# A change to a kernel

A Trainium2 kernel in raw Bass. Each change is traced through the code before it is run; then its result is given, and at the end why.

## The inputs

The reference program's inputs, by name, type and shape:

~~~text
L0_attn_x: float32 [4, 2048, 256]
L0_attn_in_proj_w: float32 [1024, 256]
L0_attn_conv_w: float32 [512, 1, 4]
L0_attn_conv_b: float32 [512]
L0_attn_x_proj_w: float32 [96, 512]
L0_attn_dt_proj_w: float32 [512, 64]
L0_attn_dt_proj_b: float32 [512]
L0_attn_A_log: float32 [512, 16]
L0_attn_out_proj_w: float32 [256, 512]
L0_ffn_Wg_DN: float32 [256, 8]
L0_ffn_Wl1_ND2H: float32 [8, 256, 1024]
L0_ffn_Wl2_NHD: float32 [8, 512, 256]
L0_c: float32 [4, 256]
L0_wmod: float32 [256, 1536]
~~~

## The kernel

This version passes the check below. Parts that the changes do not touch are left out, as marked.

~~~python
from contextlib import ExitStack
import concourse.bass as bass
from concourse import mybir
F32 = mybir.dt.float32
I32 = mybir.dt.int32
ALU = mybir.AluOpType
ACT = mybir.ActivationFunctionType
AX_X = mybir.AxisListType.X
P = 128
BATCH, SEQ, D = 4, 2048, 256
DI, DT_RANK, STATE, KCONV = 512, 64, 16, 4
NEXP, H = 8, 512
NR = NEXP - 1
T = 512
NCHUNK = BATCH * SEQ // T
CPB = SEQ // T
TT = T // P
KD = D // P
KI = DI // P
DS = 32
NSET = DI // DS
NF = P // DS
NG = STATE // NF
SPC = P // DS
RING = 8
ABANK = 4
NBANK = 3
EPS = 1e-5
BIG = 3.4028234e38
NTILE = BATCH * SEQ // P
SLOT_TILES = NTILE + NR - 1
PROJ = DT_RANK + 2 * STATE
EMPTY = 1 << 20
def hold(eng, sem, value, held):
    eng.wait_ge(sem, value)
    eng.sem_inc(held, 1)
def setup_program(nc, ins, t, mod2_dram, gb_dram):
    with ExitStack() as ctx:
        sem = lambda n: ctx.enter_context(nc.semaphore(n))
        cT = ctx.enter_context(nc.sbuf_tensor("cT", [P, KD, BATCH], F32))
        cs = ctx.enter_context(nc.sbuf_tensor("cs", [P, KD, BATCH], F32))
        csb = ctx.enter_context(nc.sbuf_tensor("csb", [P, BATCH, KD, P], F32))
        wmod = ctx.enter_context(nc.sbuf_tensor("wmod", [P, KD, 6 * D], F32))
        rows = ctx.enter_context(nc.sbuf_tensor("rows", [P, 4, D], F32))
        mod2 = ctx.enter_context(nc.sbuf_tensor("mod2", [P, 3, BATCH, D], F32))
        pos = ctx.enter_context(nc.sbuf_tensor("posm", [P, 2, D], F32))
        pc = ctx.enter_context(nc.psum_tensor("pc", [P, 2 * KD, BATCH], F32))
        pr = ctx.enter_context(nc.psum_tensor("pr", [P, 2, 2, D], F32))
# ... lines 49 to 54 left out
        def _(sp):
            sp.dma_start(cT[:], ins["c"]).then_inc(c_loaded, 16)
            sp.dma_start(wmod[:], ins["wmod"].rearrange("(k p) n -> p k n", p=P)).then_inc(c_loaded, 16)
            sp.dma_start(t["a"][:], ins["a_cols"]).then_inc(a_loaded, 16)
            sp.dma_start(t["cw"][:], ins["conv_w"]).then_inc(w_loaded, 16)
            sp.dma_start(t["cb"][:], ins["conv_b"]).then_inc(w_loaded, 16)
            sp.dma_start(t["dtb"][:], ins["dt_b"]).then_inc(w_loaded, 16)
            sp.dma_start(t["w_in"][:], ins["w_in"].rearrange("(k p) n -> p k n", p=P)).then_inc(w_loaded, 16)
            sp.dma_start(t["w_x"][:], ins["w_x"].rearrange("(k p) n -> p k n", p=P)).then_inc(w_loaded, 16)
            sp.dma_start(t["w_dt"][:], ins["w_dt"]).then_inc(w_loaded, 16)
            sp.dma_start(t["w_out"][:], ins["w_out"].rearrange("(k p) n -> p k n", p=P)).then_inc(w_loaded, 16)
            sp.wait_ge(w_loaded, 7 * 16)
            sp.wait_ge(rows_step, 5 * BATCH)
            sp.dma_start(mod2_dram, mod2[:]).then_inc(mod2_stored, 16)
            sp.dma_start(gb_dram.rearrange("(o b) d -> o b d", o=1), mod2[0:1, 2]).then_inc(mod2_stored, 16)
            sp.wait_ge(mod2_stored, 32)
        @block.gpsimd
        def _(pool):
            nc.gpsimd.memset(t["ident"][:], 0.0).then_inc(zeroed, 1)
            nc.gpsimd.memset(t["gather"][:], 0.0).then_inc(zeroed, 1)
            nc.gpsimd.memset(t["limits"][:, :, 0], BIG).then_inc(zeroed, 1)
            nc.gpsimd.memset(t["limits"][:, :, 1], -BIG).then_inc(zeroed, 1)
            nc.gpsimd.memset(t["mhalf"][:], -0.5).then_inc(zeroed, 1)
            nc.gpsimd.memset(t["state"][:], 0.0).then_inc(zeroed, 1)
            nc.gpsimd.memset(t["xpad"][:, :, 0:KCONV - 1], 0.0).then_inc(zeroed, 1)
            pool.wait_ge(zeroed, 7)
            nc.gpsimd.affine_select(out=t["ident"][:], in_=t["ident"][:], compare_op=ALU.not_equal, fill=1.0,
                                    base=0, pattern=[[-1, P]], channel_multiplier=1).then_inc(selectors, 1)
            nc.gpsimd.memset(t["limits"][:, 0:NCHUNK + 1:CPB, :], 0.0).then_inc(selectors, 1)
            for a in range(NF):
                nc.gpsimd.affine_select(out=t["gather"][:], in_=t["gather"][:], compare_op=ALU.not_equal, fill=1.0,
                                        base=-DS * a, pattern=[[-1, DS]], channel_multiplier=1).then_inc(selectors, 1)
                pool.wait_ge(selectors, 3 + a)
        @block.scalar
        def _(act):
            act.wait_ge(c_loaded, 2 * 16)
            nc.scalar.activation(cs[:], cT[:], ACT.Silu).then_inc(c_silu, 1)
            act.wait_ge(a_loaded, 16)
            nc.scalar.activation(t["a"][:], t["a"][:], ACT.Exp).then_inc(a_exp, 1)
        @block.vector
        def _(dve):
            dve.wait_ge(c_silu, 1)
            for b in range(BATCH):
                for kc in range(KD):
                    last = nc.vector.tensor_copy(csb[:, b, kc, :], cs[:, kc, b:b + 1].to_broadcast([P, P]))
            last.then_inc(c_spread, 1)
            dve.wait_ge(a_exp, 1)
            nc.vector.tensor_scalar(t["a"][:], t["a"][:], -1.0, None, ALU.mult)
            dve.wait_ge(selectors, 1)
            dve.wait_ge(w_loaded, 7 * 16)
            for j in range(KI):
                for k in range(KCONV):
                    nc.vector.tensor_scalar(t["w_conv"][:, j, k, :], t["ident"][:], t["cw"][:, j, k:k + 1], None, ALU.mult)
            dve.wait_ge(cols_ready, 1)
            nc.vector.tensor_copy(t["sa"][:], pc[:, 0:KD, :])
            nc.vector.tensor_scalar(t["ca"][:], pc[:, KD:2 * KD, :], 1.0, None, ALU.add).then_inc(cols_kept, 1)
            step = 0
            for b in range(BATCH):
                dve.wait_ge(row_ready, b + 1)
                nc.vector.tensor_copy(rows[:, 0:2, :], pr[:, 0, :, :]).then_inc(rows_step, 1)
                nc.vector.tensor_copy(mod2[:, 1, b, :], pr[:, 1, 0, :])
                nc.vector.tensor_scalar(mod2[:, 0, b, :], pr[:, 1, 1, :], 1.0, None, ALU.add).then_inc(row_kept, 1)
                dve.wait_ge(rows_step, step + 1)
                nc.vector.tensor_scalar(pos[:], rows[:, 0:2, :], 0.0, None, ALU.is_ge)
                nc.vector.tensor_scalar(rows[:, 2:4, :], rows[:, 0:2, :], -1.0, None, ALU.mult).then_inc(rows_step, 1)
                dve.wait_ge(rows_step, step + 2)
                nc.vector.tensor_tensor(rows[:, 2:4, :], rows[:, 2:4, :], rows[:, 0:2, :], ALU.max)
                nc.vector.tensor_scalar(pos[:], pos[:], 2.0, -1.0, ALU.mult, ALU.add).then_inc(rows_step, 1)
                dve.wait_ge(rows_step, step + 3)
                nc.vector.tensor_scalar(rows[:, 2:4, :], rows[:, 2:4, :], 0.25, None, ALU.max).then_inc(rows_step, 1)
                dve.wait_ge(rows_step, step + 4)
                nc.vector.tensor_tensor(t["ga"][:, b, :], rows[:, 2, :], pos[:, 0, :], ALU.mult)
                nc.vector.tensor_tensor(mod2[:, 2, b, :], rows[:, 3, :], pos[:, 1, :], ALU.mult).then_inc(rows_step, 1)
                step += 5
                dve.wait_ge(rows_step, step)
        @block.tensor
        def _(pe):
            pe.wait_ge(c_loaded, 2 * 16)
            pe.wait_ge(c_silu, 1)
            for n in range(2 * KD):
                for kc in range(KD):
                    last = nc.tensor.matmul(pc[:, n, :], wmod[:, kc, n * P:(n + 1) * P], cs[:, kc, :],
                                            start=(kc == 0), stop=(kc == KD - 1))
            last.then_inc(cols_ready, 1)
            pe.wait_ge(c_spread, 1)
            for b in range(BATCH):
                if b:
                    pe.wait_ge(row_kept, b)
                for n, part in enumerate((2, 5, 3, 4)):
                    for kc in range(KD):
                        last = nc.tensor.matmul(pr[:, n // 2, n % 2, :], csb[:, b, kc, :], wmod[:, kc, part * D:(part + 1) * D],
                                                start=(kc == 0), stop=(kc == KD - 1))
                last.then_inc(row_ready, 1)
def mamba_program(nc, ins, t, bc_dram, x1_dram):
    x_in = ins["x"].rearrange("(c t p) d -> c p t d", t=TT, p=P)
    x1_out = x1_dram.rearrange("(c t p) d -> c p t d", t=TT, p=P)
    with ExitStack() as ctx:
        sem = lambda n: ctx.enter_context(nc.semaphore(n))
        sb = lambda n, s: ctx.enter_context(nc.sbuf_tensor(n, s, F32))
        ps = lambda n, s: ctx.enter_context(nc.psum_tensor(n, s, F32))
        xin = sb("xin", [P, TT, D])
        hT = xin[:].rearrange("p t d -> p (t d)").rearrange("p (k t) -> p k t", k=KD)
        stats, mv, var, rstd = sb("stats", [P, TT, 6]), sb("mv", [P, TT, 2]), sb("var", [P, TT]), sb("rstd", [P, TT])
        xpad, us = t["xpad"], sb("us", [P, KI, T])
        res = sb("res", [P, 2, KI, T])
        xdbl_gy = sb("xdbl_gy", [P, T])
        xdbl, gy = xdbl_gy[0:PROJ, :], xdbl_gy[:].rearrange("p (h d) -> p h d", h=2)
        delta, xres = sb("delta", [P, KI, T]), sb("xres", [P, TT, D])
        du = us
        d_rep, u_rep = sb("d_rep", [P, 2, KI, T]), sb("u_rep", [P, 2, KI, T])
        relu = u_rep[:, 0]
        b_rep, c_rep = sb("b_rep", [P, 2, NG * T]), sb("c_rep", [P, 2, NG * T])
        hs = sb("hs", [P, RING, NG, T])
        state, bound = t["state"], sb("bound", [P, 2])
        banks = [ps(f"bank{i}", [P, T]) for i in range(NBANK)]
        y_ps = ps("y_ps", [P, T])
        dA = ps("dA", [P, ABANK, T])
        x_loaded, var_ready, rstd_ready, xn_ready = sem("x_loaded"), sem("var_ready"), sem("rstd_ready"), sem("xn_ready")
        ln_step, hT_ready = sem("ln_step"), sem("hT_ready")
        turned, xs_made, res_made, conv_made = sem("turned"), sem("xs_made"), sem("res_made"), sem("conv_made")
        xdbl_made, dt_made, out_made = sem("xdbl_made"), sem("dt_made"), sem("out_made")
        halo_ready = sem("halo_ready")
        xs_ready, us_pre, us_ready, res_pre, res_ready = sem("xs_ready"), sem("us_pre"), sem("us_ready"), sem("res_pre"), sem("res_ready")
        xdbl_ready, bc_kept, bc_loaded = sem("xdbl_ready"), sem("bc_kept"), sem("bc_loaded")
        sp_step, relu_ready, log_ready, delta_ready, du_ready = sem("sp_step"), sem("relu_ready"), sem("log_ready"), sem("delta_ready"), sem("du_ready")
        drep_loaded, urep_loaded = [sem("drep_loaded0"), sem("drep_loaded1")], [sem("urep_loaded0"), sem("urep_loaded1")]
        da_ready = sem("da_ready")
        dbu_done, scan_done, state_saved, hc_ready = sem("dbu_done"), sem("scan_done"), sem("state_saved"), sem("hc_ready")
        y_ready, yg_ready, gy_ready = sem("y_ready"), sem("yg_ready"), sem("gy_ready")
        held, bound_set = sem("held"), sem("bound_set")
        xres_loaded, x1_ready, x1_stored = sem("xres_loaded"), sem("x1_ready"), sem("x1_stored")
        block = ctx.enter_context(nc.Block())
        front = ([("T", k) for k in range(KD)] + [("XS", j) for j in range(KI)] + [("RS", 0), ("RS", 1)]
                 + [("CV", j) for j in range(KI)] + [("XP", 0), ("RS", 2), ("RS", 3)] + [("DT", j) for j in range(KI)])
        back = [("OP", 0), ("OP", 1)]
        bank_of = {g: i % NBANK for i, g in enumerate(front)} | {g: i + 1 for i, g in enumerate(back)}
        plan = {2: [("T", 0), ("T", 1)], 3: [("XS", 0), ("XS", 1)], 4: [("XS", 2), ("OP", 0)], 5: [("XS", 3), ("OP", 1)],
                6: [("RS", 0)], 7: [("RS", 1)], 8: [("CV", 0)], 9: [("CV", 1), ("CV", 2)], 10: [("CV", 3)],
                11: [("XP", 0), ("RS", 2)], 12: [("RS", 3), ("DT", 0), ("DT", 1)], 13: [("DT", 2), ("DT", 3)]}
        order = [g for s in range(NSET) for g in plan.get(s, [])]
        SUM_AT = 2
        SILU_AT, LOG_AT, DELTA_AT = 10, 13, 14
        made = {"T": turned, "XS": xs_made, "RS": res_made, "CV": conv_made, "XP": xdbl_made, "DT": dt_made, "OP": out_made}
        kept = {"T": hT_ready, "XS": xs_ready, "RS": res_pre, "CV": us_pre, "XP": xdbl_ready, "DT": relu_ready, "OP": gy_ready}
        many = {"T": KD, "XS": KI, "RS": KI, "CV": KI, "XP": 1, "DT": KI, "OP": 2}
        def chunk_of(g, c):
            return 0 if c is None else c + 1 if g in front else c - 1
        def count(g, c):
            return many[g[0]] * chunk_of(g, c) + g[1] + 1
        def take_bank(pe, g, c):
            same = lambda x: bank_of[x] == bank_of[g]
            is_there = lambda x, b: x in front if isinstance(b, int) and b == 0 else x in back if isinstance(b, int) and b >= NCHUNK - 1 else True
            if c is None:
                before = [(x, None) for x in front[:front.index(g)] if same(x)]
            else:
                ahead = back[:back.index(g)] if isinstance(c, int) and c == NCHUNK else order[:order.index(g)]
                before = [(x, c) for x in ahead if same(x) and is_there(x, c)]
                if not before:
                    earlier = c - 1 if not (isinstance(c, int) and c == 0) else None
                    seq = front if earlier is None else order
                    before = [(x, earlier) for x in seq if same(x) and (earlier is None or is_there(x, earlier))]
                    if not before:
                        before = [(x, c - 2) for x in order if same(x)]
            if before:
                x, b = before[-1]
                pe.wait_ge(kept[x[0]], count(x, b))
            return banks[bank_of[g]]
        def read_bank(eng, g, c):
            eng.wait_ge(made[g[0]], count(g, c))
            return banks[bank_of[g]]
        def bodies(eng, body):
            body(0, 0, False, True)
            with eng.Fori(1, NCHUNK - 2, 2) as c:
                body(c, 1, True, True)
                body(c + 1, 0, True, True)
            body(NCHUNK - 1, 1, True, False)
        @block.sync
        def _(sp):
            def load_x(f):
                sp.dma_start(xin[:], x_in[f]).then_inc(x_loaded, 16)
            def spread_bc(f, par):
                sp.wait_ge(xdbl_ready, f + 1)
                sp.dma_start(bc_dram, xdbl[DT_RANK:PROJ, :]).then_inc(bc_kept, 16)
                hold(sp, bc_kept, 16 * f + 16, held)
                if not isinstance(f, int) or f >= 2:
                    sp.wait_ge(dbu_done, NSET * (f - 1))
                    sp.wait_ge(hc_ready, NSET * (f - 1))
                for n, rep in enumerate((b_rep, c_rep)):
                    for nf in range(NF):
                        r = n * STATE + nf * NG
                        sp.dma_start(rep[DS * nf:DS * nf + DS, par, :],
                                     bc_dram[r:r + NG, :].rearrange("n t -> (n t)").partition_broadcast(DS)).then_inc(bc_loaded, 16)
            pair = lambda c, q: [(d_rep, delta, delta_ready, da_ready, drep_loaded),
                                 (u_rep, du, du_ready, dbu_done, urep_loaded)]
            def replicate(c, q):
                for rep, rows, ready, used, sems in pair(c, q):
                    hold(sp, ready, c + 1, held)
                    if not (isinstance(c, int) and c == 0 and q < 2):
                        hold(sp, used, (NG if used is da_ready else 1) * (NSET * c + KI * (q - 1)), held)
                    for nf in range(NF):
                        sp.dma_start(rep[DS * nf:DS * nf + DS, q % 2], rows[DS * q:DS * q + DS, :, :]).then_inc(sems[q % 2], 16)
            def body(c, par, back_, front_, first=False, load=True):
                replicate(c, 1)
                if back_:
                    if not first:
                        hold(sp, x1_stored, 16 * (c - 1), held)
                    sp.dma_start(xres[:], x_in[c - 1]).then_inc(xres_loaded, 16)
                replicate(c, 2)
                replicate(c, 3)
                if back_:
                    hold(sp, x1_ready, 2 * c, held)
                    sp.dma_start(x1_out[c - 1], xres[:]).then_inc(x1_stored, 16)
                if front_:
                    if load:
                        hold(sp, res_made, KI * (c + 2), held)
                        sp.dma_start(xin[:], x_in[c + 2]).then_inc(x_loaded, 16)
                    spread_bc(c + 1, 1 - par)
                    replicate(c + 1, 0)
            load_x(0)
            sp.wait_ge(res_made, KI)
            load_x(1)
            spread_bc(0, 0)
            replicate(0, 0)
            body(0, 0, False, True)
            body(1, 1, True, True, first=True)
            with sp.Fori(2, NCHUNK - 3, 2) as c:
                body(c, 0, True, True)
                body(c + 1, 1, True, True)
            body(NCHUNK - 2, 0, True, True, load=False)
            body(NCHUNK - 1, 1, True, False)
            sp.wait_ge(x1_stored, 16 * (NCHUNK - 1))
            sp.dma_start(xres[:], x_in[NCHUNK - 1]).then_inc(xres_loaded, 16)
            sp.wait_ge(x1_ready, 2 * NCHUNK)
            sp.dma_start(x1_out[NCHUNK - 1], xres[:]).then_inc(x1_stored, 16)
            sp.wait_ge(x1_stored, 16 * NCHUNK)
        @block.tensor
        def _(pe):
            def group(g, c, f, par=0):
                kind, j = g
                ps_ = take_bank(pe, g, c)
                if kind == "T":
                    if j == 0:
                        pe.wait_ge(xn_ready, f + 1)
                    for tt in range(TT):
                        last = nc.tensor.transpose(ps_[:, tt * P:(tt + 1) * P], xin[:, tt, j * P:(j + 1) * P], t["ident"][:])
                elif kind in ("XS", "RS"):
                    col = j * P + (DI if kind == "RS" else 0)
                    pe.wait_ge(hT_ready, KD * f + KD)
                    for k in range(KD):
                        last = nc.tensor.matmul(ps_[:, :], t["w_in"][:, k, col:col + P], hT[:, k, :], start=(k == 0), stop=(k == KD - 1))
                elif kind == "CV":
                    pe.wait_ge(xs_ready, KI * f + j + 1)
                    for k in range(KCONV):
                        last = nc.tensor.matmul(ps_[:, :], t["w_conv"][:, j, k, :], xpad[:, j, k:k + T], start=(k == 0), stop=(k == KCONV - 1))
                elif kind == "XP":
                    pe.wait_ge(us_ready, f + 1)
                    for k in range(KI):
                        last = nc.tensor.matmul(ps_[0:PROJ, :], t["w_x"][:, k, :], us[:, k, :], start=(k == 0), stop=(k == KI - 1))
                elif kind == "DT":
                    pe.wait_ge(xdbl_ready, f + 1)
                    last = nc.tensor.matmul(ps_[:, :], t["w_dt"][:, j * P:(j + 1) * P], xdbl[0:DT_RANK, :], start=True, stop=True)
                elif kind == "OP":
                    pe.wait_ge(yg_ready, KI * c)
                    for h in range(2):
                        for k in range(KI):
                            tt = 2 * j + h
                            last = nc.tensor.matmul(ps_[:, h * D:(h + 1) * D], res[:, 1 - par, k, tt * P:(tt + 1) * P], t["w_out"][:, k, :],
                                                    start=(k == 0), stop=(k == KI - 1))
                last.then_inc(made[kind], 1)
            def sum_states(c, j):
                pe.wait_ge(hc_ready, NSET * c + SPC * (j + 1))
                if not (isinstance(c, int) and c == 0 and j == 0):
                    pe.wait_ge(yg_ready, KI * c + j)
                for g in range(NG):
                    for q in range(SPC):
                        last = nc.tensor.matmul(y_ps[DS * q:DS * q + DS, :], t["gather"][:], hs[:, (SPC * j + q) % RING, g, :],
                                                start=(g == 0), stop=(g == NG - 1), skip_group_check=True,
                                                tile_position=(0, DS * q))
                last.then_inc(y_ready, 1)
            def body(c, par, back_, front_):
                for s in range(NSET):
                    for g in plan.get(s, []):
                        if front_ if g in front else back_:
                            group(g, c, c + 1, par)
                    if s == SUM_AT and back_:
                        sum_states(c - 1, KI - 1)
                    if s > SPC and s % SPC == SUM_AT:
                        sum_states(c, s // SPC - 1)
            for g in front:
                group(g, None, 0)
            bodies(pe, body)
            sum_states(NCHUNK - 1, KI - 1)
            for g in back:
                group(g, NCHUNK, None, 0)
        @block.scalar
        def _(act):
            def group(g, c, f, half, first=False):
                kind, j = g
                if kind == "OP":
                    return
                ps_ = read_bank(act, g, c)
                b = f // CPB
                if kind == "T":
                    if j == 0:
                        act.wait_ge(turned, KD * (f + 1))
                    nc.scalar.activation(hT[:, j, :], ps_[:, :], ACT.Identity, scale=t["ca"][:, j, bass.ds(b, 1)],
                                         bias=t["sa"][:, j, bass.ds(b, 1)]).then_inc(hT_ready, 1)
                elif kind == "XS":
                    if j == 0 and not first:
                        act.wait_ge(halo_ready, f)
                    nc.scalar.activation(xpad[:, j, KCONV - 1:], ps_[:, :], ACT.Copy).then_inc(xs_ready, 1)
                elif kind == "RS":
                    if j == 0 and not first and not (isinstance(f, int) and f == 1):
                        act.wait_ge(out_made, 2 * (f - 1))
                    nc.scalar.activation(res[:, half, j, :], ps_[:, :], ACT.Copy).then_inc(res_pre, 1)
                elif kind == "CV":
                    if j == 0 and not first:
                        for n in range(2):
                            act.wait_ge(urep_loaded[n], 16 * NF * 2 * f)
                    nc.scalar.activation(us[:, j, :], ps_[:, :], ACT.Identity, bias=t["cb"][:, j:j + 1]).then_inc(us_pre, 1)
                elif kind == "XP":
                    if not first:
                        act.wait_ge(dt_made, KI * f)
# ... lines 378 to 380 left out
                    nc.scalar.activation(xdbl[:, :], ps_[0:PROJ, :], ACT.Copy).then_inc(xdbl_ready, 1)
                elif kind == "DT":
                    n = KI * f + j
                    if j == 0 and not first:
# ... lines 385 to 391 left out
            def logs(f):
                act.wait_ge(sp_step, 2 * KI * f + 2 * KI)
                nc.scalar.activation(delta[:], delta[:], ACT.Ln, bias=1.0).then_inc(log_ready, 1)
# ... lines 395 to 409 left out
            def body(c, par, back_, front_):
                for s in range(NSET):
                    exps(c, s)
                    if s == 0:
                        silu_res(c, par)
                    if front_:
                        for g in plan.get(s, []):
                            group(g, c, c + 1, 1 - par)
                        if s == SILU_AT:
                            silu_u(c + 1)
                        if s == LOG_AT:
                            logs(c + 1)
            for g in front:
                if g == ("XP", 0):
                    silu_u(0)
                group(g, None, 0, 0, first=True)
            logs(0)
            bodies(act, body)
        @block.vector
        def _(dve):
# ... lines 430 to 485 left out
            def residual(c, j):
                g = ("OP", j)
                ps_ = read_bank(dve, g, c)
                if j == 0:
# ... lines 490 to 496 left out
            def body(c, par, back_, front_):
                states_in(c, 0, par)
                for s in range(NSET):
                    if (s + 1) % KI:
                        states_in(c, s + 1, par)
                    scan_set(c, s)
                    if (s + 1) % KI == 0 and s + 1 < NSET:
                        states_in(c, s + 1, par)
                    if front_:
                        if s == 0:
                            layernorm(c + 1)
                            halo(c + 1)
                        if s == 1:
                            normalize(c + 1)
                    if back_ and s == 3:
                        gate_y(c - 1, SPC - 1, 1 - par)
                    if back_ and s in (6, 7):
                        residual(c, s - 6)
                    if s > SPC and s % SPC == 3:
                        gate_y(c, s // SPC - 1, par)
                    if front_ and s == DELTA_AT:
                        deltas(c + 1)
            layernorm(0)
            normalize(0)
            deltas(0)
            bodies(dve, body)
            gate_y(NCHUNK - 1, KI - 1, 1)
            residual(NCHUNK, 0)
            residual(NCHUNK, 1)
        @block.gpsimd
        def _(pool):
            def rsqrt(f):
                pool.wait_ge(var_ready, f + 1)
                nc.gpsimd.tensor_tensor(rstd[:], var[:], t["mhalf"][:, 0:TT], ALU.pow).then_inc(rstd_ready, 1)
            def body(c, par, back_, front_):
                if not (isinstance(c, int) and c == 0):
                    pool.wait_ge(state_saved, NSET * c)
                nc.gpsimd.tensor_copy(bound[:], t["limits"][:, c + 1, :]).then_inc(bound_set, 1)
                pool.wait_ge(bound_set, c + 1)
                for s in range(NSET):
                    n = NSET * c + s
                    slot = s % RING
                    hold(pool, scan_done, NG * (n + 1), held)
                    nc.gpsimd.tensor_scalar(state[:, NG * s:NG * s + NG], hs[:, slot, :, T - 1], bound[:, 0:1], bound[:, 1:2], ALU.min, ALU.max).then_inc(state_saved, 1)
                    if s == 0:
                        pool.wait_ge(bc_loaded, 16 * 2 * NF * (c + 1))
                    pool.wait_ge(state_saved, n + 1)
                    nc.gpsimd.tensor_tensor(hs[:, slot, :, :], hs[:, slot, :, :],
                                            c_rep[:, par, :].rearrange("p (g t) -> p g t", g=NG), ALU.mult).then_inc(hc_ready, 1)
                    if s == 0 and front_:
                        rsqrt(c + 1)
            rsqrt(0)
            bodies(pool, body)
def shared_program(nc, ins, t, mod2_dram, x1_dram, rows_dram, slots_dram):
    x1_in = x1_dram.rearrange("(c t p) d -> c p t d", t=TT, p=P)
    rows_out = rows_dram.rearrange("(c t p) (w d) -> w c p t d", t=TT, p=P, w=2)
    with ExitStack() as ctx:
        sem = lambda n: ctx.enter_context(nc.semaphore(n))
        sb = lambda n, s, dt=F32: ctx.enter_context(nc.sbuf_tensor(n, s, dt))
        ps = lambda n, s: ctx.enter_context(nc.psum_tensor(n, s, F32))
# ... lines 557 to 562 left out
        yg = sb("yg", [P, TT, D])
        empty = sb("empty", [P, SLOT_TILES, 2], I32)
        t_ps, a_ps, b_ps = ps("t_ps", [P, KD, T]), ps("a_ps", [P, 2, T]), ps("b_ps", [P, 2, T])
        y_ps, l_ps = ps("y2_ps", [P, 2, D]), ps("l_ps", [P, TT, NEXP])
# ... lines 567 to 574 left out
        block = ctx.enter_context(nc.Block())
        def bodies(eng, body):
            body(0, 0, 0, True)
            with eng.Fori(1, NCHUNK - 2, 2) as c:
                body(c, 1, (c - 1) // 2, True)
                body(c + 1, 0, (c + 1) // 2, True)
            body(NCHUNK - 1, 1, NCHUNK // 2 - 1, False)
        first = lambda c, n=1: isinstance(c, int) and c < n
        @block.sync
        def _(sp):
            def load(c, par):
                sp.dma_start(x1[:, par], x1_in[c]).then_inc(x1_loaded[par], 16)
            def body(c, par, k, more):
                if more:
                    if not first(c):
                        hold(sp, acc_stored[1 - par], 16 * ((c + 1) // 2), held)
                    load(c + 1, 1 - par)
                sp.wait_ge(h2_ready, c + 1)
                sp.dma_start(rows_out[0, c], h2[:, par]).then_inc(h2_stored[par], 16)
                sp.wait_ge(acc_ready, c + 1)
                sp.dma_start(rows_out[1, c], x1[:, par]).then_inc(acc_stored[par], 16)
            load(0, 0)
            sp.dma_start(mod2[:], mod2_dram).then_inc(w_loaded, 16)
            sp.dma_start(wg[:], ins["wg"].rearrange("(k p) n -> p k n", p=P)).then_inc(w_loaded, 16)
            sp.dma_start(w1s[:], ins["w1"][NEXP - 1].rearrange("(k p) n -> p k n", p=P)).then_inc(w_loaded, 16)
            sp.dma_start(w2s[:], ins["w2"][NEXP - 1].rearrange("(k p) n -> p k n", p=P)).then_inc(w_loaded, 16)
            bodies(sp, body)
            sp.wait_ge(empty_set, 2)
            sp.dma_start(slots_dram.rearrange("(p k) w -> p k w", p=P), empty[:]).then_inc(slots_set, 16)
            sp.wait_ge(slots_set, 16)
            for par in range(2):
                sp.wait_ge(h2_stored[par], 16 * NCHUNK // 2)
                sp.wait_ge(acc_stored[par], 16 * NCHUNK // 2)
        @block.gpsimd
        def _(pool):
            def rsqrt(c):
                pool.wait_ge(var_ready, c + 1)
                nc.gpsimd.tensor_tensor(rstd[:], var[:], t["mhalf"][:, 0:TT], ALU.pow).then_inc(rstd_ready, 1)
            nc.gpsimd.memset(empty[:, :, 0], EMPTY).then_inc(empty_set, 1)
            nc.gpsimd.memset(empty[:, :, 1], 0).then_inc(empty_set, 1)
            rsqrt(0)
            bodies(pool, lambda c, par, k, more: rsqrt(c + 1) if more else None)
        @block.tensor
        def _(pe):
            def turn(c, par):
                pe.wait_ge(h2_ready, c + 1)
                for k in range(KD):
                    if not first(c):
                        pe.wait_ge(h2T_ready, KD * (c - 1) + k + 1)
                    for tt in range(TT):
                        last = nc.tensor.transpose(t_ps[:, k, tt * P:(tt + 1) * P], h2[:, par, tt, k * P:(k + 1) * P], t["ident"][:])
                    last.then_inc(turned, 1)
            def logits(c, par):
                pe.wait_ge(h2T_ready, KD * (c + 1))
                if not first(c):
                    pe.wait_ge(logits_kept, c)
                for tt in range(TT):
                    for k in range(KD):
                        last = nc.tensor.matmul(l_ps[:, tt, :], h2T[:, par, k, tt * P:(tt + 1) * P], wg[:, k, :], start=(k == 0), stop=(k == KD - 1))
                last.then_inc(logits_made, 1)
            def expert_in(c, par):
                pe.wait_ge(h2T_ready, KD * (c + 1))
                for m in range(KI):
                    if not (first(c) and m < 2):
                        pe.wait_ge(hid_ready, KI * c + m - 1)
                    for z, col in ((a_ps, m * P), (b_ps, H + m * P)):
                        for k in range(KD):
                            last = nc.tensor.matmul(z[:, m % 2, :], w1s[:, k, col:col + P], h2T[:, par, k, :], start=(k == 0), stop=(k == KD - 1))
                    last.then_inc(z_made, 1)
            def expert_out(c):
                pe.wait_ge(hid_ready, KI * (c + 1))
                for h in range(2):
                    if not (first(c) and h == 0):
                        pe.wait_ge(y_used, 2 * c + h)
                    for i in range(2):
                        tt = 2 * h + i
                        for k in range(KI):
                            last = nc.tensor.matmul(y_ps[:, i, :], hid[:, k, tt * P:(tt + 1) * P], w2s[:, k, :], start=(k == 0), stop=(k == KI - 1))
                    last.then_inc(y_made, 1)
            def body(c, par, k, more):
                logits(c, par)
                expert_in(c, par)
                if more:
                    turn(c + 1, 1 - par)
                expert_out(c)
            turn(0, 0)
            pe.wait_ge(w_loaded, 4 * 16)
            bodies(pe, body)
        @block.scalar
        def _(act):
            def keep_turned(c, par):
                for k in range(KD):
                    act.wait_ge(turned, KD * c + k + 1)
                    if k == 0 and not first(c, 2):
                        act.wait_ge(z_made, KI * (c - 1))
                        act.wait_ge(logits_made, c - 1)
                    nc.scalar.activation(h2T[:, par, k, :], t_ps[:, k, :], ACT.Copy).then_inc(h2T_ready, 1)
            def body(c, par, k_, more):
                for m in range(KI):
                    act.wait_ge(z_made, KI * c + m + 1)
                    if not (first(c) and m < 2):
                        act.wait_ge(hid_ready, KI * c + m - 1)
                    nc.scalar.activation(sg[:, m % 2, :], b_ps[:, m % 2, :], ACT.Silu).then_inc(silu_ready, 1)
                if more:
                    keep_turned(c + 1, 1 - par)
                act.wait_ge(gate_step, 5 * c + 1)
                nc.scalar.activation(gs[:, 1, :], gs[:, 0, :], ACT.Exp).then_inc(gate_exp, 1)
            for e in range(NR):
                act.dma_start(t["w1r"][:, e], ins["w1"][e].rearrange("(k p) n -> p k n", p=P)).then_inc(w_routed, 16)
                act.dma_start(t["w2r"][:, e], ins["w2"][e].rearrange("(k p) n -> p k n", p=P)).then_inc(w_routed, 16)
            keep_turned(0, 0)
            bodies(act, body)
            act.wait_ge(w_routed, 2 * NR * 16)
        @block.vector
        def _(dve):
# ... lines 690 to 727 left out
            def body(c, par, k, more):
                gate_in(c)
                for m in range(KI):
                    dve.wait_ge(silu_ready, KI * c + m + 1)
                    if m == 0 and not first(c):
                        dve.wait_ge(y_made, 2 * c)
                    nc.vector.tensor_tensor(hid[:, m, :], a_ps[:, m % 2, :], sg[:, m % 2, :], ALU.mult).then_inc(hid_ready, 1)
                    if m == 1 and more:
                        layernorm(c + 1, 1 - par, (c + 1) // 2)
                    if m == 2 and more:
                        modulate(c + 1, 1 - par, (c + 1) // 2)
                gate_out(c)
                dve.wait_ge(gate_step, 5 * c + 5)
                for tt in range(TT):
                    if tt % 2 == 0:
                        dve.wait_ge(y_made, 2 * c + tt // 2 + 1)
                    if tt == 0 and not first(c):
                        dve.wait_ge(acc_ready, c)
                    last = nc.vector.scalar_tensor_tensor(out=yg[:, tt, :], in0=y_ps[:, tt % 2, :], scalar=gs[:, 5, tt:tt + 1],
                                                          in1=mod2[:, 2, c // CPB, :], op0=ALU.mult, op1=ALU.mult)
                    if tt % 2 == 1:
                        last.then_inc(y_used, 1)
                dve.wait_ge(y_used, 2 * c + 2)
                nc.vector.tensor_tensor(x1[:, par], x1[:, par], yg[:], ALU.add).then_inc(acc_ready, 1)
            layernorm(0, 0, 0)
            dve.wait_ge(w_loaded, 4 * 16)
            modulate(0, 0, 0)
            bodies(dve, body)
def routing_program(nc, t, slots_dram):
    NE = NTILE * NR
    with ExitStack() as ctx:
        sem = lambda n: ctx.enter_context(nc.semaphore(n))
        sb = lambda n, s, dt=F32: ctx.enter_context(nc.sbuf_tensor(n, s, dt))
        logits, meta, owner = t["logits"], t["meta"], t["owner"]
        ex, p, mask, one, work = (sb(n, [P, NTILE, NR]) for n in ("ex", "prob", "mask", "one", "work"))
        mx, sm, rs, pm, taken, ss, pos = (sb(n, [P, NTILE]) for n in ("mx", "sm", "rs", "pm", "taken", "ss", "pos"))
        below, ones, each128, kidx = sb("below", [P, P]), sb("ones", [P, P]), sb("each128", [P, NTILE]), sb("kidx", [P, SLOT_TILES])
        incl, more = sb("incl", [P, NR, NTILE]), sb("more", [P, NR, NTILE])
        nt, tend, base, own = sb("nt", [P, NR]), sb("tend", [P, NR]), sb("base", [P, NR]), sb("own", [P, SLOT_TILES])
        posi, lane, slot = sb("posi", [P, NTILE], I32), sb("lane", [P, NTILE], I32), sb("slot", [P, NTILE], I32)
        info, slots = sb("info", [P, NTILE, 2], I32), sb("slots", [P, SLOT_TILES, 2], I32)
        prefix, total = (ctx.enter_context(nc.psum_tensor(n, [P, NTILE, NR], F32)) for n in ("prefix", "total"))
        consts, tri, step, exped, counted = sem("consts"), sem("tri"), sem("step"), sem("exped"), sem("counted")
# ... lines 771 to 773 left out
        @block.gpsimd
        def _(pool):
            nc.gpsimd.memset(below[:], 1.0).then_inc(tri, 1)
            nc.gpsimd.memset(ones[:], 1.0).then_inc(consts, 1)
            nc.gpsimd.iota(each128[:], pattern=[[P, NTILE]], base=0, channel_multiplier=0, allow_small_or_imprecise_dtypes=True).then_inc(consts, 1)
            nc.gpsimd.iota(kidx[:], pattern=[[1, SLOT_TILES]], base=0, channel_multiplier=0, allow_small_or_imprecise_dtypes=True).then_inc(consts, 1)
            nc.gpsimd.iota(info[:, :, 0], pattern=[[P, NTILE]], base=0, channel_multiplier=1).then_inc(consts, 1)
            pool.wait_ge(tri, 1)
            nc.gpsimd.affine_select(out=below[:], in_=below[:], compare_op=ALU.is_gt, fill=0.0, base=0,
                                    pattern=[[1, P]], channel_multiplier=-1).then_inc(consts, 1)
            pool.wait_ge(slots_ready, 1)
            pool.wait_ge(consts, 5)
            for j in range(NTILE):
                nc.gpsimd.indirect_dma_start(slots_dram, bass.IndirectOffsetOnAxis(slot[:, j:j + 1], 0), info[:, j, :], None).then_inc(scattered, 16)
        @block.sync
        def _(sp):
            sp.wait_ge(scattered, 16 * NTILE)
            sp.dma_start(slots[:], slots_dram.rearrange("(p k) w -> p k w", p=P)).then_inc(loaded, 16)
            sp.wait_ge(loaded, 16)
        @block.scalar
        def _(act):
            act.wait_ge(shifted, 1)
            nc.scalar.activation(ex[:], ex[:], ACT.Exp).then_inc(exped, 1)
        @block.tensor
        def _(pe):
            pe.wait_ge(onehot, 1)
            pe.wait_ge(consts, 5)
            flat = lambda x: x[:].rearrange("p j e -> p (j e)")
            nc.tensor.matmul(flat(prefix), below[:], flat(one), start=True, stop=True)
            nc.tensor.matmul(flat(total), ones[:], flat(one), start=True, stop=True).then_inc(counted, 1)
        @block.vector
        def _(dve):
            done = [0]
            def link(ins):
                done[0] += 1
                ins.then_inc(step, 1)
                dve.wait_ge(step, done[0])
            wide = lambda x: x[:].unsqueeze(2).to_broadcast([P, NTILE, NR])
            v = nc.vector
            routed = logits[:, :, 0:NR]
            link(v.tensor_reduce(mx[:], routed, AX_X, ALU.max))
            v.tensor_tensor(ex[:], routed, wide(mx), ALU.subtract).then_inc(shifted, 1)
            dve.wait_ge(exped, 1)
            link(v.tensor_reduce(sm[:], ex[:], AX_X, ALU.add))
            link(v.reciprocal(rs[:], sm[:]))
            link(v.tensor_tensor(p[:], ex[:], wide(rs), ALU.mult))
            link(v.tensor_reduce(pm[:], p[:], AX_X, ALU.max))
            link(v.tensor_tensor(mask[:], p[:], wide(pm), ALU.is_ge))
            link(v.tensor_copy(taken[:], mask[:, :, 0]))
            link(v.tensor_copy(one[:, :, 0], mask[:, :, 0]))
            for e in range(1, NR - 1):
                link(v.tensor_tensor(one[:, :, e], mask[:, :, e], taken[:], ALU.is_gt))
                link(v.tensor_tensor(taken[:], taken[:], mask[:, :, e], ALU.max))
            link(v.tensor_scalar(one[:, :, NR - 1], taken[:], -1.0, 1.0, ALU.mult, ALU.add))
            v.tensor_copy(work[:], one[:]).then_inc(onehot, 1)
            dve.wait_ge(onehot, 1)
            link(v.tensor_tensor(work[:], p[:], one[:], ALU.mult))
            link(v.tensor_reduce(ss[:], work[:], AX_X, ALU.add))
            link(v.reciprocal(rs[:], ss[:]))
            dve.wait_ge(consts, 5)
            link(v.tensor_tensor(info[:].bitcast(F32)[:, :, 1], ss[:], rs[:], ALU.mult))
            dve.wait_ge(counted, 1)
            for e in range(NR):
                link(v.tensor_tensor_scan(incl[:, e, :], ones[:, 0:NTILE], total[:, :, e], 0.0, ALU.mult, ALU.add))
            for e in range(NR):
                link(v.tensor_scalar(more[:, e, :], each128[:], incl[:, e, NTILE - 1:NTILE], None, ALU.is_lt))
            link(v.tensor_reduce(nt[:], more[:], AX_X, ALU.add))
            link(v.tensor_tensor_scan(tend[:], ones[:, 0:NR], nt[:], 0.0, ALU.mult, ALU.add))
            link(v.tensor_tensor(base[:], tend[:], nt[:], ALU.subtract))
            link(v.tensor_scalar(base[:], base[:], float(P), None, ALU.mult))
            link(v.tensor_tensor(work[:], prefix[:], incl[:].rearrange("p e j -> p j e"), ALU.add))
            link(v.tensor_tensor(work[:], work[:], total[:], ALU.subtract))
            link(v.tensor_tensor(work[:], work[:], base[:].unsqueeze(1).to_broadcast([P, NTILE, NR]), ALU.add))
            link(v.tensor_tensor(work[:], work[:], one[:], ALU.mult))
            link(v.tensor_reduce(pos[:], work[:], AX_X, ALU.add))
            link(v.tensor_copy(posi[:], pos[:]))
            link(v.tensor_scalar(lane[:], posi[:], P - 1, None, ALU.bitwise_and))
            link(v.tensor_scalar(posi[:], posi[:], P.bit_length() - 1, None, ALU.logical_shift_right))
            v.scalar_tensor_tensor(out=slot[:], in0=lane[:], scalar=float(SLOT_TILES), in1=posi[:], op0=ALU.mult, op1=ALU.add).then_inc(slots_ready, 1)
            link(v.tensor_scalar(own[:], kidx[:], tend[:, 0:1], None, ALU.is_ge))
            for e in range(1, NR):
                link(v.scalar_tensor_tensor(out=own[:], in0=kidx[:], scalar=tend[:, e:e + 1], in1=own[:], op0=ALU.is_ge, op1=ALU.add))
            link(v.tensor_scalar(owner[:], own[:], float(NR - 1), None, ALU.min))
            dve.wait_ge(loaded, 16)
            link(v.tensor_scalar(meta[:, :, 0], slots[:, :, 0], float(BATCH * SEQ - 1), None, ALU.min))
            link(v.tensor_scalar(meta[:, :, 1], meta[:, :, 0], SEQ.bit_length() - 1, None, ALU.logical_shift_right))
            link(v.tensor_copy(meta[:, :, 2:4], slots[:]))
def experts_program(nc, t, rows_dram, gb_dram, out):
    NB = 4
    with ExitStack() as ctx:
        sem = lambda n: ctx.enter_context(nc.semaphore(n))
        sb = lambda n, s, dt=F32: ctx.enter_context(nc.sbuf_tensor(n, s, dt))
        ps = lambda n, s: ctx.enter_context(nc.psum_tensor(n, s, F32))
        cur, rows, gbr = sb("cur", [P, NB, 4], I32), sb("rows_sb", [P, NB, 2 * D]), sb("gbr", [P, NB, D])
        outr = sb("outr", [P, NB, D])
        hT, sg, hid, hidT = sb("hT5", [P, 2, KD, P]), sb("sg5", [P, 2, H]), sb("hid5", [P, 2, H]), sb("hidT5", [P, KI, P])
        z = ps("z5", [P, 2, 2, H])
        t_ps, ht_ps, y_ps = ps("t5_ps", [P, KD, P]), ps("ht5_ps", [P, KI, P]), ps("y5_ps", [P, D])
        held = sem("held5")
        cur_ready, fetched = sem("cur_ready"), [sem(f"fetched{i}") for i in range(NB)]
        turned, hT_ready, z_made, silu_ready = sem("turned5"), sem("hT5_ready"), sem("z5_made"), sem("silu5_ready")
        hid_ready, hid_turned, hidT_ready, y_made = sem("hid5_ready"), sem("hid5_turned"), sem("hidT5_ready"), sem("y5_made")
        y_used, out_ready, stored = sem("y5_used"), sem("out5_ready"), [sem(f"stored{i}") for i in range(NB)]
        block = ctx.enter_context(nc.Block())
        N = SLOT_TILES
        first = lambda k, n: isinstance(k, int) and k < n
        def tile_at(k, d):
            if isinstance(k, int):
                return k + d, (k + d) % NB, (k + d) // NB
            return k + d, (1 + d) % NB, (k - 1) // NB + (1 + d) // NB
        def bodies(eng, body, straight=1):
            body(lambda d: tile_at(0, d))
            with eng.Fori(1, N - straight - NB + 1, NB) as k:
                for i in range(NB):
                    body(lambda d: tile_at(k, i + d))
            for k in range(N - straight, N):
                body(lambda d: tile_at(k, d))
        assert (N - 2) % NB == 0
        is_last = lambda k, n: isinstance(k, int) and k >= N - n
        @block.gpsimd
        def _(pool):
            def fetch(k, q, n):
                if not first(k, NB):
                    pool.wait_ge(stored[q], 16 * n)
                nc.gpsimd.tensor_copy(cur[:, q, :], t["meta"][:, k, :]).then_inc(cur_ready, 1)
                hold(pool, cur_ready, k + 1, held)
                nc.gpsimd.indirect_dma_start(rows[:, q, :], None, rows_dram, bass.IndirectOffsetOnAxis(cur[:, q, 0:1], 0)).then_inc(fetched[q], 16)
                nc.gpsimd.indirect_dma_start(gbr[:, q, :], None, gb_dram, bass.IndirectOffsetOnAxis(cur[:, q, 1:2], 0)).then_inc(fetched[q], 16)
            def store(k, q, n):
                hold(pool, out_ready, k + 1, held)
                nc.gpsimd.indirect_dma_start(out, bass.IndirectOffsetOnAxis(cur[:, q, 2:3], 0), outr[:, q, :], None,
                                             bounds_check=BATCH * SEQ - 1, oob_is_err=False).then_inc(stored[q], 16)
            def body(at):
                if not first(at(0)[0], 1):
                    store(*at(-1))
                if not is_last(at(0)[0], 2):
                    fetch(*at(2))
            for k in range(2):
                fetch(*tile_at(k, 0))
            bodies(pool, body, straight=1 + NB)
            store(*tile_at(N - 1, 0))
            for q in range(NB):
                pool.wait_ge(stored[q], 16 * ((N - 1 - q) // NB + 1))
        @block.tensor
        def _(pe):
            def turn(k, q, n):
                pe.wait_ge(fetched[q], 32 * n + 32)
                if not first(k, 1):
                    pe.wait_ge(hT_ready, k)
                for i in range(KD):
                    last = nc.tensor.transpose(t_ps[:, i, :], rows[:, q, i * P:(i + 1) * P], t["ident"][:])
                last.then_inc(turned, 1)
            def expert_in(k, q):
                e = pe.value_load(t["owner"][0:1, bass.ds(k, 1)], min_val=0, max_val=NR - 1)
                pe.wait_ge(hT_ready, k + 1)
                if not first(k, 2):
                    pe.wait_ge(hid_ready, k - 1)
                for half in range(2):
                    for i in range(KD):
                        last = nc.tensor.matmul(z[:, q % 2, half, :], hT[:, q % 2, i, :], t["w1r"][:, e, i, half * H:(half + 1) * H],
                                                start=(i == 0), stop=(i == KD - 1))
                last.then_inc(z_made, 1)
            def turn_hid(k, q):
                pe.wait_ge(hid_ready, k + 1)
                if not first(k, 1):
                    pe.wait_ge(hidT_ready, k)
                for i in range(KI):
                    last = nc.tensor.transpose(ht_ps[:, i, :], hid[:, q % 2, i * P:(i + 1) * P], t["ident"][:])
                last.then_inc(hid_turned, 1)
            def expert_out(k, q):
                e = pe.value_load(t["owner"][0:1, bass.ds(k, 1)], min_val=0, max_val=NR - 1)
                pe.wait_ge(hidT_ready, k + 1)
                if not first(k, 1):
                    pe.wait_ge(y_used, k)
                for i in range(KI):
                    last = nc.tensor.matmul(y_ps[:, :], hidT[:, i, :], t["w2r"][:, e, i, :], start=(i == 0), stop=(i == KI - 1))
                last.then_inc(y_made, 1)
            def body(at):
                k, q, n = at(0)
                expert_in(k, q)
                if not first(k, 1):
                    turn_hid(*at(-1)[:2])
                if not is_last(k, 1):
                    turn(*at(1))
                if not first(k, 1):
                    expert_out(*at(-1)[:2])
            turn(0, 0, 0)
            bodies(pe, body)
            turn_hid(N - 1, (N - 1) % NB)
            expert_out(N - 1, (N - 1) % NB)
        @block.scalar
        def _(act):
            def keep_turned(k, q):
                act.wait_ge(turned, k + 1)
                if not first(k, 2):
                    act.wait_ge(z_made, k - 1)
                nc.scalar.activation(hT[:, q % 2], t_ps[:], ACT.Copy).then_inc(hT_ready, 1)
            def keep_hid(k):
                act.wait_ge(hid_turned, k + 1)
                if not first(k, 1):
                    act.wait_ge(y_made, k)
                nc.scalar.activation(hidT[:], ht_ps[:], ACT.Copy).then_inc(hidT_ready, 1)
            def body(at):
                k, q, n = at(0)
                if not first(k, 1):
                    keep_hid(k - 1)
                if not is_last(k, 1):
                    keep_turned(k + 1, (q + 1) % NB)
                act.wait_ge(z_made, k + 1)
                if not first(k, 2):
                    act.wait_ge(hid_ready, k - 1)
                nc.scalar.activation(sg[:, q % 2, :], z[:, q % 2, 1, :], ACT.Silu).then_inc(silu_ready, 1)
            keep_turned(0, 0)
            bodies(act, body)
            keep_hid(N - 1)
        @block.vector
        def _(dve):
            def combine(k, q, n):
                dve.wait_ge(y_made, k + 1)
                dve.wait_ge(fetched[q], 32 * n + 32)
                if not first(k, NB):
                    dve.wait_ge(stored[q], 16 * n)
                nc.vector.scalar_tensor_tensor(out=outr[:, q, :], in0=y_ps[:, :], scalar=cur[:, q, 3:4].bitcast(F32), in1=gbr[:, q, :],
                                               op0=ALU.mult, op1=ALU.mult).then_inc(y_used, 1)
                dve.wait_ge(y_used, k + 1)
                nc.vector.tensor_tensor(outr[:, q, :], outr[:, q, :], rows[:, q, D:2 * D], ALU.add).then_inc(out_ready, 1)
            def body(at):
                k, q, n = at(0)
                dve.wait_ge(silu_ready, k + 1)
                if not first(k, 2):
                    dve.wait_ge(hid_turned, k - 1)
                nc.vector.tensor_tensor(hid[:, q % 2, :], z[:, q % 2, 0, :], sg[:, q % 2, :], ALU.mult).then_inc(hid_ready, 1)
                if not first(k, 1):
                    combine(*at(-1))
            bodies(dve, body)
            combine(*tile_at(N - 1, 0))
def build(nc, ins, out):
    dram = lambda n, s: nc.dram_tensor(n, s, F32, kind="Internal").ap()
    mod2_dram = dram("mod2_rows", [P, 3, BATCH, D])
    gb_dram, rows_dram = dram("gb_rows", [BATCH, D]), dram("token_rows", [BATCH * SEQ, 2 * D])
    slots_dram = nc.dram_tensor("slots_list", [P * SLOT_TILES, 2], I32, kind="Internal").ap()
    bc_dram, x1_dram = dram("bc_rows", [2 * STATE, T]), dram("x1", [BATCH * SEQ, D])
    with ExitStack() as ctx:
        sb = lambda n, s: ctx.enter_context(nc.sbuf_tensor(n, s, F32))
        keep = {"ident": sb("ident", [P, P]), "mhalf": sb("mhalf", [P, 8])}
        with ExitStack() as inner:
            sb = lambda n, s: inner.enter_context(nc.sbuf_tensor(n, s, F32))
# ... lines 1021 to 1028 left out
        with ExitStack() as inner:
            sb = lambda n, s, dt=F32: inner.enter_context(nc.sbuf_tensor(n, s, dt))
            t = keep | {"w1r": sb("w1r", [P, NR, KD, 2 * H]), "w2r": sb("w2r", [P, NR, KI, D]), "logits": sb("logits", [P, NTILE, NEXP]),
                        "meta": sb("meta", [P, SLOT_TILES, 4], I32), "owner": sb("owner", [P, SLOT_TILES], I32)}
            shared_program(nc, ins, t, mod2_dram, x1_dram, rows_dram, slots_dram)
            routing_program(nc, t, slots_dram)
# ... lines 1035 to 1049 left out
def kernel(**inputs):
# ... lines 1051 to 1054 left out
    ins = {k[3:]: nc.dram_tensor(k, v.shape, mybir.dt.from_np(v.dtype), kind="ExternalInput").ap() for k, v in arrays.items()}
    out = nc.dram_tensor("out", [BATCH * SEQ, D], F32, kind="ExternalOutput").ap()
# ... lines 1057 to 1060 left out
~~~

## The check

Each version is built for the chip and then run in the instruction-level simulator with its race detector on. The run must end, and the outputs must be finite and agree with the reference within bounds. A version can fail by a data race, a semaphore race, a deadlock, NaN or inf, wrong values, a read of memory that it has not written, or a refusal by the build. The simulator fills memory that was never written with NaN and refuses most reads of bytes that still belong to an earlier tile.

## Change 1, to the kernel above

~~~diff
--- before.py
+++ after.py
@@ -188,9 +188,7 @@
                  + [("CV", j) for j in range(KI)] + [("XP", 0), ("RS", 2), ("RS", 3)] + [("DT", j) for j in range(KI)])
         back = [("OP", 0), ("OP", 1)]
         bank_of = {g: i % NBANK for i, g in enumerate(front)} | {g: i + 1 for i, g in enumerate(back)}
-        plan = {2: [("T", 0), ("T", 1)], 3: [("XS", 0), ("XS", 1)], 4: [("XS", 2), ("OP", 0)], 5: [("XS", 3), ("OP", 1)],
-                6: [("RS", 0)], 7: [("RS", 1)], 8: [("CV", 0)], 9: [("CV", 1), ("CV", 2)], 10: [("CV", 3)],
-                11: [("XP", 0), ("RS", 2)], 12: [("RS", 3), ("DT", 0), ("DT", 1)], 13: [("DT", 2), ("DT", 3)]}
+        plan = {2: [('T', 0), ('T', 1)], 3: [('XS', 0), ('XS', 1)], 4: [('OP', 0), ('XS', 2)], 5: [('OP', 1), ('XS', 3)], 6: [('RS', 0)], 7: [('RS', 1)], 8: [('CV', 0)], 9: [('CV', 1), ('CV', 2)], 10: [('CV', 3)], 11: [('XP', 0), ('DT', 0), ('DT', 1)], 12: [('DT', 2), ('DT', 3)], 13: [('RS', 2)], 14: [('RS', 3)]}
         order = [g for s in range(NSET) for g in plan.get(s, [])]
         SUM_AT = 2
         SILU_AT, LOG_AT, DELTA_AT = 10, 13, 14
~~~

### Trace

1. There is one hunk, and it replaces `plan`.
   - In s=4 and s=5, `OP 0` and `OP 1` now precede `XS 2` and `XS 3`.
   - `DT 0` and `DT 1` move to s=11, and `DT 2` and `DT 3` to s=12.
   - `RS 2` moves to s=13 and `RS 3` to s=14.
   - `front` and `bank_of` are unchanged, but `order` changes, and with it the waits of `take_bank`. The PSUM banks touched are 0 to 2. The semaphores are those of `made` and `kept`.

2. Bank assignment from `i % NBANK`:
   - bank 0: T0, XS1, RS0, CV1, XP, DT0, DT3.
   - bank 1: T1, XS2, RS1, CV2, RS2, DT1, plus OP0.
   - bank 2: XS0, XS3, CV0, CV3, RS3, DT2, plus OP1.

   In the new `order`, bank 1 runs T1, OP0, XS2, RS1, CV2, DT1, RS2. Bank 2 runs XS0, OP1, XS3, CV0, CV3, DT2, RS3. Bank 0 keeps its sequence.

3. Does the wrap to the next chunk still name the last user? At c=0, T1 has nothing ahead, so `seq = front` gives DT1 with chunk None and `relu_ready` >= 2. That is the last bank 1 user of the prologue. At c=1, T1 takes RS2 of c-1 and waits `res_pre` >= 4*1+3 = 7, which is right. At c=15, OP0 finds no back group ahead and takes RS2 of chunk 14, `res_pre` >= 63. At `c == NCHUNK`, OP0 takes OP0 of 15. No bank is reused without a wait, so no bank conflict comes from the reorder.

4. Do the late groups keep their order against `made` and `kept`? Within each kind, j still rises, so `count` stays valid, and ACT walks the same `plan`. XP at s=11 needs `us_ready`, and `silu_u(c + 1)` is issued at ACT s=10. `logs` at s=13 comes after all DT groups. RS3 at s=14 precedes `silu_res` of the next body. Sync waits `res_made` >= KI*(c+2) only after `replicate(c, 3)`, and PE reaches RS3 without needing chunk c+1's replicas. DT now writes `relu = u_rep[:, 0]` one set earlier. Its guard lies in left out lines 385 to 391, so that point stays open.

5. What does XS2 wait on now? At c=0, `is_there` drops OP0 and XS2 waits on T1, which is harmless. At c=1, `before[-1]` is OP0 with c=1. `chunk_of` gives 0 and the count is 2*0+0+1 = 1. PE therefore issues OP0, then stops at `pe.wait_ge(kept["OP"], 1)`, which is `gy_ready` >= 1, before XS2. In the old order XS2 preceded OP0, and OP0's bank was next taken by RS1 at s=7.

6. Who supplies that `gy_ready`? ACT's `group` returns at once for OP. `read_bank(dve, g, c)` for OP is in `residual`, called by `if back_ and s in (6, 7): residual(c, s - 6)`. `residual(1, 0)` thus stands on DVE behind `scan_set(1, 6)`. The increment itself is in left out lines, but OP's bank is released only after this read.

7. Can DVE reach s=6 while PE stands at s=4? ACT at s=4 runs `exps(1, 4)` and then the plan: OP0 returns, and XS2 does `eng.wait_ge(made["XS"], ...)`, which is `xs_made` >= 4*2+3 = 11. That comes from the very XS2 matmul PE has not issued. ACT's queue is strict FIFO as the Trainium skill's PSUM page states, so `exps(1, 5)` and `exps(1, 6)` stay behind this wait.

8. Could the exps run far enough ahead? The body of `exps` is left out. `dA` is `[P, ABANK, T]` with ABANK = 4 and NG = 4, so it holds exactly one set's decays. Three banks plus `y_ps` plus four fill all eight banks. Even if `exps(c, s)` produced one set ahead, set 6 would not exist while ACT stands at s=4. `scan_set(1, 6)` cannot complete, so `residual(1, 0)` is never reached.

9. The circle: PE's XS2 waits `gy_ready` from DVE s=6. DVE waits for decays from ACT s=5 and s=6. ACT waits `xs_made` from PE's XS2. No timing opens it, since each engine's stream is in order. XS3 at s=5 has the same shape against `residual(1, 1)` at DVE s=7, and it additionally precedes `sum_states(c, 0)` at PE s=6.

10. Does anything fail earlier? Chunk 0's body has `back_` False, so it holds no OP. Its new order met only closed checks, apart from the unseen relu guard. The circle is certain at the first trip of the loop, c=1, on every schedule, unless that open point fails first. The forecast is a deadlock among PE, ACT and DVE.

Verdict before the run: it deadlocks (chance of passing: 3 in 100).

### Result

The version deadlocked.

~~~text
DeadlockException: Deadlock detected!
simulate(): machine quiescent with 7 timeline(s) still parked — deadlock:
  Core 0: ACT waits for PE, PE waits for DVE, DVE waits for ACT.
  The program has branches, so an instruction said to be still to come may never run.
  Core 0: ACT is stuck at I-2048 (Activation, kernel.py:363): xs_made (Sem121) is 10 and must be >= 11. PE I-1134 (Matmult, kernel.py:302) adds 1 on each pass of its loop, and PE is stuck in that loop at I-1156; 7 more instructions would add to it.
  Core 0: PE is stuck at I-1156 (EventSemaphore, just before kernel.py:302): gy_ready (Sem152) is 0 and must be >= 1. DVE I-3329 (TensorTensor, kernel.py:491) would add 1, but comes 21 instructions after I-3285, where DVE is stuck; 7 more instructions would add to it.
  Core 0: DVE is stuck at I-3285 (TensorScalarPtr, kernel.py:477): da_ready (Sem145) is 84 and must be >= 85. ACT I-1919 (Activation, kernel.py:407) adds 1 on each pass of its loop, and ACT is stuck in that loop at I-2048; 191 more instructions would add to it.
  Core 0: SP is stuck at I-406 (EventSemaphore, just before kernel.py:253): da_ready (Sem145) is 84 and must be >= 96. ACT I-1919 (Activation, kernel.py:407) adds 1 on each pass of its loop, and ACT is stuck in that loop at I-2048; 191 more instructions would add to it.
  Core 0: PL is stuck at I-4452 (EventSemaphore, just before kernel.py:538): scan_done (Sem147) is 84 and must be >= 88. DVE I-3110 (TensorScalarPtr, kernel.py:477) adds 1 on each pass of its loop, and DVE is stuck in that loop at I-3285; 191 more instructions would add to it.
~~~

## Trying a fix

Step 9 names the circle. ACT lacks `xs_made` 11 (has 10) from `XS 2`; PE, before that group, lacks `gy_ready` 1 from `residual(1, 0)`; DVE lacks `da_ready` 85, set 5's first decay. The swaps in s=4 and s=5 cause it; both must go back.

~~~diff
--- before.py
+++ after.py
@@ -189,5 +189,5 @@
         back = [("OP", 0), ("OP", 1)]
         bank_of = {g: i % NBANK for i, g in enumerate(front)} | {g: i + 1 for i, g in enumerate(back)}
-        plan = {2: [('T', 0), ('T', 1)], 3: [('XS', 0), ('XS', 1)], 4: [('OP', 0), ('XS', 2)], 5: [('OP', 1), ('XS', 3)], 6: [('RS', 0)], 7: [('RS', 1)], 8: [('CV', 0)], 9: [('CV', 1), ('CV', 2)], 10: [('CV', 3)], 11: [('XP', 0), ('DT', 0), ('DT', 1)], 12: [('DT', 2), ('DT', 3)], 13: [('RS', 2)], 14: [('RS', 3)]}
+        plan = {2: [('T', 0), ('T', 1)], 3: [('XS', 0), ('XS', 1)], 4: [('XS', 2), ('OP', 0)], 5: [('XS', 3), ('OP', 1)], 6: [('RS', 0)], 7: [('RS', 1)], 8: [('CV', 0)], 9: [('CV', 1), ('CV', 2)], 10: [('CV', 3)], 11: [('XP', 0), ('DT', 0), ('DT', 1)], 12: [('DT', 2), ('DT', 3)], 13: [('RS', 2)], 14: [('RS', 3)]}
         order = [g for s in range(NSET) for g in plan.get(s, [])]
         SUM_AT = 2
~~~

`XS 2` now waits on T1 and `XS 3` on XS0, both kept by ACT earlier. The OP banks pass to RS1 at s=7 and CV0 at s=8, after ACT has issued `exps` of sets 6 and 7 that the residuals need. The moved DT and RS groups stay. DT0's write to `relu` at s=11 likely waits for `dbu_done` of set 11, which DVE reaches before `scan_set(c, 10)`. That guard is left out, so some risk remains. Chance of passing: 88 in 100.

The patched version passed the check.

The pass confirms that putting `XS 2` and `XS 3` ahead of the OP groups removes the circle, and that the DT and RS moves hold in the simulator; the patched version was not run on a chip. The patch cures the fault and gives up the early `OP 0` and `OP 1`. The two swaps were not tested apart. The guard on `relu` was guessed from left-out lines, and the pass does not show its wording.

## Why change 1 failed

The deciding rule comes from the code: in `take_bank`, a bank's next user waits for the last user's consumer. Before the change, the next user of each OP group's bank came late enough in `plan` for ACT to have issued the decays that DVE needed to reach that group's `residual`. A chip would hang too, since these are plain waits in in-order streams; the Trainium skill's page on debugging hangs names unsatisfiable semaphore waits as a cause.

The trace in hindsight. The forecast was right. Steps 5 to 9 decided it.

Step 6 left the `gy_ready` increment to unseen lines; the message places it on DVE I-3329. Step 8 allowed for exps running a set ahead, with the body of `exps` left out. `da_ready` at 84 shows that ACT had issued exactly sets 0 to 4 of c=1, so DVE starves already at set 5, within step 9's circle.

Step 4's open point, the guard on `relu` with DT one set earlier, could be settled by the deadlocked run for chunk 0's body only, where no race was reported. The patched version keeps those DT places and passes, with no race reported and its values within bounds, so the guard suffices in the simulator.

To carry over. When groups that share a PSUM bank are reordered in a static plan, recompute which group each one now waits on. Then check that the engine freeing that bank can get there without needing work that stands, on any engine, itself included, behind a wait on the delayed group.
